# A change to a kernel

A Trainium2 kernel in raw Bass. Each change is traced through the code before it is run; then its result is given, and at the end why.

## The inputs

From the reference program:

~~~python
kernel_name = 'mk_seq_postln_d2_jaxref_r8_95e276'
~~~

The reference program's inputs, by name, type and shape:

~~~text
L0_attn_x: float32 [4, 512, 128]
L0_attn_ln_g: float32 [128]
L0_attn_ln_b: float32 [128]
L0_attn_W_h: float32 [128, 512]
L0_attn_b_h: float32 [512]
L0_attn_W_qk: float32 [128, 128]
L0_attn_b_qk: float32 [128]
L0_attn_os_gamma: float32 [4, 128]
L0_attn_os_beta: float32 [4, 128]
L0_attn_rel_emb: float32 [32, 1]
L0_attn_W_out: float32 [256, 128]
L0_attn_b_out: float32 [128]
L0_ffn_Wg: float32 [128, 8]
L0_ffn_We: float32 [8, 128, 128]
L1_attn_w_qkv: float32 [384, 128]
L1_attn_wq_map: float32 [8, 8]
L1_attn_bq_map: float32 [8]
L1_attn_wk_map: float32 [8, 8]
L1_attn_bk_map: float32 [8]
L1_attn_w_out: float32 [128, 128]
L1_ffn_bn_gamma: float32 [128]
L1_ffn_bn_beta: float32 [128]
L1_ffn_w_q: float32 [2048, 128]
L1_ffn_keys_p: float32 [8, 32, 2, 128]
L1_ffn_down: float32 [8192, 128]
L1_ffn_up: float32 [8192, 128]
~~~

## The kernel

This version passes the check below. Parts that the changes do not touch are left out, as marked.

~~~python
import itertools
from contextlib import ExitStack
import numpy as np
import concourse.bass as bass
from concourse import mybir
ALU = mybir.AluOpType
ACT = mybir.ActivationFunctionType
X = mybir.AxisListType.X
F32 = mybir.dt.float32
BF16 = mybir.dt.bfloat16
F16 = mybir.dt.float16
U32 = mybir.dt.uint32
P = 128
# ... lines 14 to 22 left out
def wait(eng, s, b, k=None):
    eng.wait_ge(s.h, s.at(b, s.per if k is None else k))
# ... lines 25 to 33 left out
def bucket_runs(group):
    row = [bucket_of(m - (group - 1)) for m in range(2 * group - 1)]
    runs, i = [], 0
    while i < len(row):
        j = i + 1
        step = row[j] - row[i] if j < len(row) and row[j] - row[i] in (0, 1) else 0
        while j < len(row) and row[j] - row[j - 1] == step:
            j += 1
        runs.append((i, j - i, row[i], step))
        i = j
    return runs
def build(nc, x, ln_g, ln_b, W_h, b_h, W_qk, b_qk, os_gamma, os_beta, rel_emb, W_out, b_out, Wg, We,
          w_qkv, wq_map, bq_map, wk_map, bk_map, w_out, bn_gamma, bn_beta, w_q, keys_p, down, up, out):
    B, N, D = x.shape
    HID = W_h.shape[1] // 2
    EC = HID // P
    GROUP = 32
    T = N // P
    E = Wg.shape[1]
    HEADS, HD = D // wq_map.shape[0], wq_map.shape[0]
    QUADS = HEADS // 4
    NH, NK, _, KD = keys_p.shape
    K = 8
    SETS = 2 * NH
    EH = NK * NK // P
    PAIRS = T // 2
    ctx = ExitStack()
    with ctx:
        def sb(name, shape, dt=F32):
            return ctx.enter_context(nc.sbuf_tensor(name, shape, dt))
        def sem(name, per=1):
            s = Sem(ctx.enter_context(nc.semaphore(name)), per)
            return s
        psum = ctx.enter_context(nc.psum_tensor("psum", [P, 8, 512], F32))
        bank = [psum[:, i, :] for i in range(8)]
        ident = sb("ident", [P, P])
# ... lines 70 to 79 left out
        wh, bh_gate, bh_v = sb("wh", [P, 2 * HID]), sb("bh_gate", [P, EC]), sb("bh_v", [P, HID])
# ... lines 81 to 83 left out
        wout0, bout = sb("wout0", [P, EC, P]), sb("bout", [P, P])
# ... lines 85 to 89 left out
        wout1, wout1_t = sb("wout1", [P, P]), sb("wout1_t", [P, P])
# ... lines 91 to 93 left out
        x3t = sb("x3t", [P, B * N])
        x3 = sb("x3", [P, B * T, P])
        bn_raw = sb("bn_raw", [P, B, 6])
        bn_mv, bn_scale = sb("bn_mv", [P, 2]), sb("bn_scale", [P, 1])
        xall = sb("xall", [P, B * T, P])
# ... lines 99 to 115 left out
        shared.B, shared.D, shared.E, shared.EC, shared.EH, shared.GROUP = B, D, E, EC, EH, GROUP
        shared.HD, shared.HEADS, shared.HID, shared.K, shared.N, shared.NH = HD, HEADS, HID, K, N, NH
        shared.NK, shared.PAIRS, shared.QUADS, shared.SETS, shared.T, shared.arrived = NK, PAIRS, QUADS, SETS, T, arrived
        shared.b_col, shared.bank, shared.bc, shared.bet, shared.bh_gate, shared.bh_v = b_col, bank, bc, bet, bh_gate, bh_v
# ... lines 120 to 125 left out
        shared.w_out, shared.w_q, shared.keys_p, shared.down, shared.up, shared.KD = w_out, w_q, keys_p, down, up, KD
        shared.bn_gamma, shared.bn_beta, shared.rel_emb, shared.x, shared.col, shared.rows = bn_gamma, bn_beta, rel_emb, x, col, rows
        shared.bout, shared.bqk_col, shared.causal, shared.down_t, shared.g_col = bout, bqk_col, causal, down_t, g_col
        shared.gam, shared.ident, shared.iota_hi, shared.iota_k, shared.iota_lo = gam, ident, iota_hi, iota_k, iota_lo
        shared.keysim, shared.map_bias, shared.minus_half, shared.out, shared.same_quad, shared.upw = keysim, map_bias, minus_half, out, same_quad, upw
        shared.wcomb, shared.we, shared.wg, shared.wh, shared.wout0, shared.wout1_t = wcomb, we, wg, wh, wout0, wout1_t
        shared.wqk, shared.x3, shared.x3t, shared.x_in, shared.xall = wqk, x3, x3t, x_in, xall
        shared.psum, shared.rel_ok = psum, loaded["rel_first"]
        layers(nc, shared)
        peer(nc, shared)
def layers(nc, v):
    B, N, D, T, E, EC, HID = v.B, v.N, v.D, v.T, v.E, v.EC, v.HID
    HEADS, HD, QUADS, GROUP = v.HEADS, v.HD, v.QUADS, v.GROUP
    bank, psum, ident, bc, arrived = v.bank, v.psum, v.ident, v.bc, v.arrived
# ... lines 140 to 145 stand in the diff
    ctx = ExitStack()
    with ctx:
        def sb(name, shape, dt=F32):
            return ctx.enter_context(nc.sbuf_tensor(name, shape, dt))
        def sem(name, per=1):
            return Sem(ctx.enter_context(nc.semaphore(name)), per)
        def xh(b, u):
            return v.x3[:, T * b + u, :]
        def normed_t(b):
            return v.x3t[:, N * b:N * b + N]
        qk_t = sb("qk_t", [P, N])
        heads_t = sb("heads_t", [P, 4, N])
        gate_t = sb("gate_t", [P, EC, N])
        val = sb("val", [P, T, HID])
        sim = sb("sim", [P, T, P])
        attn_t = sb("attn_t", [P, T, P])
# ... lines 162 to 168 stand in the diff
        gate = sb("gate", [P, T, E])
        top, topi = sb("top", [P, T, 8]), sb("topi", [P, T, 8], U32)
        kept = sb("kept", [P, T])
        iota_rows = sb("iota_rows", [P, T, E], BF16)
        logits, iota_t, chosen = (bank[6][:, T * E * k:T * E * k + T * E].rearrange("p (t e) -> p t e", t=T) for k in (0, 1, 4))
        hits = bank[6][:, 2 * T * E:4 * T * E].rearrange("p (j t e) -> p j t e", j=2, t=T)
        gate_sum = bank[6][:, 5 * T * E:5 * T * E + T]
        wexp = sb("wexp", [P, T, E])
        z2 = sb("z2", [P, T, P])
        x2 = sb("x2", [P, 2, T, P])
        x_stats, x_mv, x_rstd = sb("x_stats", [P, T, 6]), sb("x_mv", [P, T, 2]), sb("x_rstd", [P, T, 1])
        a_stats, a_mv, a_rstd = sb("a_stats", [P, T, 6]), sb("a_mv", [P, T, 2]), sb("a_rstd", [P, T, 1])
        x2t = sb("x2t", [P, N])
        pm = sb("pm", [P, T, 2 * HEADS, HD])
# ... lines 183 to 185 left out
        feat = sb("feat", [P, T, 2, HEADS, 32])
        values, vrest = sb("values", [P, T, HEADS, HD]), sb("vrest", [P, T, HEADS, HD])
        vparts = sb("vparts", [P, T, HEADS, 3, VW], BF16)
        k16 = sb("k16", [P, T, HEADS, 32], F16)
        k_t = sb("k_t", [P, T, QUADS, P], F16)
        q_hi, q_lo = sb("q_hi", [P, T, QUADS, P], F16), sb("q_lo", [P, T, QUADS, P], F16)
        s_hi, s_lo = sb("s_hi", [P, 2, 4, N], F16), sb("s_lo", [P, 2, 4, N], F16)
        ident16 = sb("ident16", [P, P], F16)
        masked0 = sb("masked0", [P, 4, N])
        masked = (masked0, feat[:, 0:2].rearrange("p t i h f -> p (t i h f)").rearrange("p (g n) -> p g n", g=4))
        sums = pe_in[:].rearrange("p r i d -> p (r i d)")[:, 0:T * HEADS * VW]\
            .rearrange("p (t h f) -> p t h f", t=T, f=VW)
        state = sb("state", [P, T - 1, QUADS, 4, VW])
        state_parts = sb("state_parts", [P, T - 1, QUADS, 4, 3, VW], BF16)
# ... lines 200 to 206 stand in the diff
        wqn, downn = sb("wqn", [P, SETS, P]), sb("downn", [P, EH, P])
        keysn, keys_t = sb("keysn", [P, 2, 2, KD]), sb("keys_t", [P, 2, 2, P])
        iota_u = sb("iota_u", [P, P])
        consts, bias_clear = sem("consts"), sem("bias_clear")
        spread_mm, maps_ok, comb_mm, comb_ok = sem("spread_mm"), sem("maps_ok"), sem("comb_mm"), sem("comb_ok")
        keys_mm, keys_ok, down_mm, down_ok = sem("keys_mm"), sem("keys_ok"), sem("down_mm", 2), sem("down_ok", 2)
        keysim_mm, bias_mm, bias_ok = sem("keysim_mm"), sem("bias_mm"), sem("bias_ok")
        x_var, x_root = sem("x_var"), sem("x_root")
        runs = bucket_runs(GROUP)
        def load_run(eng, group, run):
            pos, n, first, step = run
            src = bass.AP(v.rel_emb.tensor, v.rel_emb.offset + first, [[step, n], [1, 1]])
            v.load(eng, group, v.rel_row[pos:pos + n].rearrange("(n a) -> n a", a=1), src)
        pads, ident16_ok = sem("pads"), sem("ident16_ok")
        xh_ok, xht_mm, normed_ok = sem("xh_ok", T), sem("xht_mm"), sem("normed_ok")
        qk_mm, gate_mm, val_mm = sem("qk_mm"), sem("gate_mm", EC), sem("val_mm", 2)
        qk_ok, gate_ok, val_ok = sem("qk_ok"), sem("gate_ok", EC), sem("val_ok", 2)
# ... lines 224 to 227 left out
        outt_mm, gated_ok, out_mm = sem("outt_mm", EC), sem("gated_ok", EC), sem("out_mm")
        xres_ok, x1_ok = sem("xres_ok", 2), sem("x1_ok", T)
        x1t_mm, x1t_ok, logit_mm = sem("x1t_mm"), sem("x1t_ok"), sem("logit_mm")
        top_ok, shift_ok, found_ok, exp_ok = sem("top_ok"), sem("shift_ok"), sem("found_ok"), sem("exp_ok")
        iota_ok, choice_ok = sem("iota_ok"), sem("choice_ok")
        y_mm, y_used, x2_ok = sem("y_mm", T), sem("y_used", T), sem("x2_ok", T)
        x2t_mm, x2t_ok = sem("x2t_mm", 2), sem("x2t_ok", 2)
        qkv_mm, pm_ok, v_ok = sem("qkv_mm", T), sem("pm_ok", 2), sem("v_ok", 2)
        min_ok, neg_ok = sem("min_ok", 2), sem("neg_ok", 2)
        pos_ok, fexp_ok, feat_ok = sem("pos_ok", 2), sem("fexp_ok", 2), sem("feat_ok", 2)
        v1_ok, vrest_ok, v2_ok, v3_ok = sem("v1_ok"), sem("vrest_ok"), sem("v2_ok"), sem("v3_ok")
        twice_ok, khi_ok, k16_ok = sem("twice_ok", 2), sem("khi_ok", 2), sem("k16_ok", T)
        ft_mm, qlo_ok, qhi_ok, ft_ok = sem("ft_mm", T), sem("qlo_ok", T), sem("qhi_ok", T), sem("ft_ok", T)
        a_mm, masked_ok, shi_ok, slo_ok = sem("a_mm", 4 * T), sem("masked_ok", 4 * T), sem("shi_ok", 4 * T), sem("slo_ok", 4 * T)
# ... lines 242 to 248 stand in the diff
        own = sem("dve_own", 0)
        with nc.Block() as block:
            @block.sync
            def _(sp):
                def load_x(b):
                    sp.dma_start(v.xall[:, T * b:T * b + T, :], v.x[b].rearrange("(t p) d -> p t d", p=P))\
                        .then_inc(v.x_in[b].h, 16)
                load, col, rows = v.load, v.col, v.rows
                load_x(0)
                load(sp, "ln", v.g_col[:], col(v.ln_g))
                load(sp, "ln", v.b_col[:], col(v.ln_b))
                load(sp, "proj", v.wqk[:], v.W_qk)
                load(sp, "proj", v.wh[:], v.W_h)
                load(sp, "proj", v.bqk_col[:], col(v.b_qk))
# ... lines 263 to 274 left out
                load(sp, "out0", v.wout0[:], v.W_out.rearrange("(c p) n -> p c n", p=P))
# ... lines 276 to 283 left out
            def _(act):
# ... lines 285 to 313 left out
                def a_link(b):
                    wait(act, link_mm, b)
                    nc.scalar.copy(link[:].rearrange("p t d -> p (t d)"), bank[3][:]).then_inc(link_ok.h, 1)
                def a_kv(b):
                    wait(act, kv_mm, b)
                    nc.scalar.mul(kv[:], bank[0][:, 0:HID], 1.0 / N).then_inc(kv_ok.h, 1)
                def a_x1t(b):
                    wait(act, x1t_mm, b)
                    nc.scalar.copy(x1t[:], bank[0][:]).then_inc(x1t_ok.h, 1)
# ... lines 323 to 325 left out
                def b_x2t(b, p):
                    half = slice(2 * P * p, 2 * P * p + 2 * P)
                    act.wait_ge(x2t_mm.h, 2 * b + p + 1)
                    nc.scalar.copy(x2t[:, half], bank[7][:, half]).then_inc(x2t_ok.h, 1)
                def b_maps(b, i):
                    act.wait_ge(qkv_mm.h, T * b + 2 * i + 2)
                    q = QKV_BANK[2 * i]
                    nc.scalar.copy(pm[:, 2 * i:2 * i + 2].rearrange("p t h d -> p t (h d)"),
                                   psum[:, q:q + 2, 0:2 * P]).then_inc(pm_ok.h, 1)
                def b_values(b, i):
                    wait(act, qkv_mm, b, 2 * i + 2)
                    q = QKV_BANK[2 * i]
                    nc.scalar.copy(values[:, 2 * i:2 * i + 2],
                                   psum[:, q:q + 2, 2 * P:3 * P].rearrange("p t (h d) -> p t h d", d=HD))\
                        .then_inc(v_ok.h, 1)
                def b_value_head(b):
                    wait(act, v_ok, b)
                    nc.scalar.copy(vparts[:, :, :, 0, 0:HD], values[:]).then_inc(v1_ok.h, 1)
# ... lines 344 to 348 left out
                def b_features(b, i):
# ... lines 350 to 353 left out
                    nc.scalar.copy(feat[:, tiles, 0, :, 2 * HD:4 * HD], feat[:, tiles, 0, :, 0:2 * HD])\
                        .then_inc(twice_ok.h, 1)
                def b_value_part(b):
                    wait(act, vrest_ok, b)
                    nc.scalar.copy(vparts[:, :, :, 1, 0:HD], vrest[:]).then_inc(v2_ok.h, 1)
                def b_transposed(b, u):
# ... lines 360 to 362 left out
                    nc.scalar.copy(k_t[:, u].rearrange("p c t -> p (c t)"), bank[q + 1]).then_inc(ft_ok.h, 1)
                def b_high_scores(b, u, groups=range(4)):
                    for g in groups:
                        wait(act, masked_ok, b, 4 * u + g + 1)
                        if u >= 2 and g == 0:
                            wait(act, num_mm, b, u - 1)
                        nc.scalar.copy(s_hi[:, u % 2, g, :], masked[u % 2][:, g, :]).then_inc(shi_ok.h, 1)
                def b_state_head(b):
                    wait(act, st_ok, b)
                    nc.scalar.copy(part[0], state_flat).then_inc(st1_ok.h, 1)
                def b_state_rest(b):
                    wait(act, st_rest, b)
                    nc.scalar.copy(part[1], state_flat).then_inc(st2_ok.h, 1)
                def b_yt(b):
                    wait(act, yt_mm, b)
# ... lines 378 to 384 stand in the diff
                load, rows = v.load, v.rows
                load(act, "l1", v.wqkv[:], v.w_qkv.rearrange("(i p) d -> p i d", p=P))
                for i, (w, bias) in enumerate(((v.wq_map, v.bq_map), (v.wk_map, v.bk_map))):
                    load(act, "l1", v.maps_t[:, i, :], w.rearrange("e d -> d e"))
                    load(act, "l1", v.map_bias[:, i, :], rows(bias))
                load(act, "l1", v.wout1[:], v.w_out)
                load(act, "keys", wqn[:], v.w_q.rearrange("(s p) d -> p s d", p=P))
                load(act, "keys", keysn[:].rearrange("p a s k -> p a (s k)"),
                     v.keys_p.rearrange("(a h) k s d -> (h k) a (s d)", a=2))
                for run in runs[0:len(runs) // 2]:
                    load_run(act, "rel_first", run)
                arrived(act, "ln")
                a_normed(0)
                a_normed(1)
# ... lines 399 to 409 left out
                nc.scalar.copy(ident16[:], ident[:]).then_inc(ident16_ok.h, 1)
# ... lines 411 to 464 left out
            def _(pool):
# ... lines 466 to 470 left out
                def a_residual(b):
                    wait(pool, xh_ok, b)
                    xs = v.xall[:, T * b:T * b + T, :]
                    nc.gpsimd.tensor_tensor(xs, xs, xs, ALU.add).then_inc(xres_ok.h, 1)
                    wait(pool, xres_ok, b, 1)
                    if b == 0:
                        arrived(pool, "out0")
                    nc.gpsimd.tensor_tensor(xs, xs, bc(v.bout[:].unsqueeze(1), [P, T, P]), ALU.add)\
                        .then_inc(xres_ok.h, 1)
                def a_heads(b, h):
# ... lines 481 to 483 left out
                    nc.gpsimd.tensor_scalar(heads_t[:, h, :], qk_t[:], v.gam[:, h:h + 1], v.bet[:, h:h + 1],
                                            ALU.mult, ALU.add).then_inc(lin_ok.h, 1)
# ... lines 486 to 500 left out
                def b_low_scores(b, u, groups=range(4)):
                    if u == 0 and b + 1 < B:
                        pool.wait_ge(x1_ok.h, T * (b + 2))
# ... lines 504 to 519 left out
                nc.gpsimd.memset(v.ident[:], 0.0)
# ... lines 521 to 532 left out
                nc.gpsimd.affine_select(v.ident[:], v.ident[:], pattern=[[-1, P]], compare_op=ALU.not_equal, fill=1.0,
# ... lines 534 to 569 left out
                root(a_var, a_root, a_rstd, 0, 1)
                for p in range(2):
                    root(a_var, a_root, a_rstd, 0, 2 + p, slice(2 * p, 2 * p + 2))
                for s in range(1, B + 1):
                    a, b = s, s - 1
                    b_negative(b, 0)
                    if b > 0:
                        root(b_var, b_root, b_rstd, b - 1, 1)
# ... lines 578 to 583 left out
                    if a < B:
                        root(a_var, a_root, a_rstd, a, 1)
# ... lines 586 to 592 left out
                    if a < B:
                        for p in range(2):
                            root(a_var, a_root, a_rstd, a, 2 + p, slice(2 * p, 2 * p + 2))
                root(b_var, b_root, b_rstd, B - 1, 1)
            @block.vector
            def _(dve):
                def step(ins):
                    ins.then_inc(own.h, 1)
                    own.seen += 1
                    dve.wait_ge(own.h, own.seen)
                def spread_of(src, stats, mv, rstd, var_ok, tiles=slice(0, T)):
                    for u in range(tiles.start, tiles.stop):
                        ins = nc.vector.bn_stats(stats[:, u, :], src(u))
                    step(ins)
                    for u in range(tiles.start, tiles.stop):
                        ins = nc.vector.bn_aggr(mv[:, u, :], stats[:, u, :])
                    step(ins)
                    nc.vector.tensor_scalar(rstd[:, tiles], mv[:, tiles, 1:2], EPS, None, ALU.add).then_inc(var_ok.h, 1)
                def normal(src, dst, mv, rstd, done, tiles=slice(0, T)):
                    for u in range(tiles.start, tiles.stop):
                        nc.vector.tensor_scalar(dst(u), src(u), mv[:, u, 0:1], rstd[:, u, :], ALU.subtract, ALU.mult)\
                            .then_inc(done.h, 1)
                def a_spread(b):
                    dve.wait_ge(v.x_in[b].h, 16)
                    spread_of(lambda u: v.xall[:, T * b + u, :], x_stats, x_mv, x_rstd, x_var)
                def a_xh(b):
                    wait(dve, x_root, b)
                    normal(lambda u: v.xall[:, T * b + u, :], lambda u: xh(b, u), x_mv, x_rstd, xh_ok)
                def a_attn(b):
                    wait(dve, sim_mm, b)
                    step(nc.vector.scalar_tensor_tensor(sim[:], bank[2][:].rearrange("p (t i) -> p t i", t=T),
                                                        1.0 / GROUP, bc(v.bias_t[:].unsqueeze(1), [P, T, P]),
                                                        ALU.mult, ALU.add))
                    nc.vector.scalar_tensor_tensor(attn_t[:], sim[:], 0.0, sim[:], ALU.max, ALU.mult)\
                        .then_inc(attn_ok.h, 1)
                def a_gated(b, c):
                    wait(dve, outt_mm, b, c + 1)
# ... lines 630 to 645 stand in the diff
                        ins = nc.vector.max(top[:, u, :], logits[:, u, :])
                    ins.then_inc(top_ok.h, 1)
                    dve.wait_ge(top_ok.h, b + 1)
                    nc.vector.tensor_tensor(gate[:], logits, bc(top[:, :, 0:1], [P, T, E]), ALU.subtract)\
                        .then_inc(shift_ok.h, 1)
                    for u in range(T):
                        ins = nc.vector.max_index(topi[:, u, :], top[:, u, :], logits[:, u, :])
                    ins.then_inc(found_ok.h, 1)
                    dve.wait_ge(found_ok.h, b + 1)
                    for j in range(2):
                        ins = nc.vector.tensor_tensor(hits[:, j], iota_t, bc(topi[:, :, j:j + 1], [P, T, E]), ALU.is_equal)
                    step(ins)
                    step(nc.vector.tensor_reduce(chosen, hits.rearrange("p j t e -> p t e j"), X, ALU.add))
                def a_choice(b):
                    dve.wait_ge(exp_ok.h, b + 1)
                    nc.vector.tensor_tensor(chosen, chosen, gate[:], ALU.mult)
                    step(nc.vector.tensor_reduce(gate_sum, gate[:], X, ALU.add))
                    step(nc.vector.tensor_reduce(kept[:], chosen, X, ALU.add))
                    step(nc.vector.scalar_tensor_tensor(lsum[:], gate_sum, 1e-9, kept[:], ALU.mult, ALU.add))
                    step(nc.vector.reciprocal(lsum[:], lsum[:]))
# ... lines 666 to 668 left out
                def a_experts(b, p):
                    for e in range(E):
                        for t in range(2):
# ... lines 672 to 677 left out
                            ins = nc.vector.scalar_tensor_tensor(z2[:, u, :], src, wexp[:, u, e:e + 1],
                                                                 (z2 if e else x1)[:, u, :], ALU.mult, ALU.add)
# ... lines 680 to 684 left out
                def a_z2(b, p):
                    wait(dve, y_used, b, 2 * p + 2)
                    spread_of(lambda u: z2[:, u, :], a_stats, a_mv, a_rstd, a_var, slice(2 * p, 2 * p + 2))
                def a_x2(b, p):
                    wait(dve, a_root, b, 2 + p)
                    normal(lambda u: z2[:, u, :], lambda u: x2[:, b % 2, u, :], a_mv, a_rstd, x2_ok, slice(2 * p, 2 * p + 2))
                def b_maps(b, i):
# ... lines 692 to 695 left out
                    step(nc.vector.tensor_reduce(pmax[:, rows], half, X, ALU.max))
# ... lines 697 to 699 left out
                def b_features(b, i):
                    rows = slice(4 * HEADS * i, 4 * HEADS * (i + 1))
                    wait(dve, fexp_ok, b, i + 1)
                    step(nc.vector.tensor_reduce(psum_[:, rows], pe_in[:, rows], X, ALU.add))
                    step(nc.vector.reciprocal(prec[:, rows], psum_[:, rows]))
# ... lines 705 to 735 left out
                def b_states(b):
# ... lines 737 to 743 left out
                    step(ins)
                    for u in range(1, T - 1):
                        ins = nc.vector.tensor_tensor(state[:, u], raw[u], state[:, u - 1], ALU.add)
                        if u < T - 2:
                            step(ins)
                    ins.then_inc(st_ok.h, 1)
                def b_summed(b, u):
                    wait(dve, num_mm, b, u + 1)
                    nc.vector.tensor_reduce(
                        sums[:, u], bank[7 - u % 2][:, 0:HEADS * 3 * VW].rearrange("p (h a f) -> p h f a", a=3, f=VW),
                        X, ALU.add).then_inc(sums_ok.h, 1)
                def b_y(b):
                    wait(dve, sums_ok, b)
                    step(nc.vector.tensor_scalar(den[:], sums[:, :, :, HD], 1e-6 * SCORE_SCALE, None, ALU.max))
                    step(nc.vector.reciprocal(den[:], den[:]))
# ... lines 759 to 774 stand in the diff
                def tables():
                    dve.wait_ge(consts.h, 1)
                    dve.wait_ge(rows_clear.h, 1)
                    nc.vector.tensor_copy(iota_rows[0:1], bc(iota_u[0:1, 0:E].unsqueeze(1), [1, T, E])).then_inc(iota_ok.h, 1)
                    nc.vector.tensor_copy(v.iota_k[:], iota_u[:, 0:v.K])
                    nc.vector.tensor_copy(v.iota_hi[:], bc(iota_u[:, 0:EH].unsqueeze(2), [P, EH, 2]))
                    step(nc.vector.tensor_copy(v.iota_lo[:], bc(iota_u[:].unsqueeze(2), [P, P, 2])))
                def maps():
                    dve.wait_ge(consts.h, 4)
                    arrived(dve, "l1")
                    dve.wait_ge(spread_mm.h, 1)
                    for i in range(2):
                        ins = nc.vector.tensor_tensor(v.maps_bd[:, i], v.same8[:],
                                                      bc(bank[4][:, HD * i:HD * i + HD].unsqueeze(1), [P, HEADS, HD]),
                                                      ALU.mult)
                    ins.then_inc(maps_ok.h, 1)
                def bias_parts(i, src):
# ... lines 792 to 796 left out
                    step(nc.vector.tensor_copy(shape(head), src))
                    step(nc.vector.tensor_tensor(shape(rest), src, shape(head), ALU.subtract))
                    step(nc.vector.tensor_copy(middle, rest))
# ... lines 800 to 805 left out
                def combined():
                    dve.wait_ge(comb_mm.h, 1)
                    nc.vector.tensor_copy(v.wcomb[:], bank[5][:, 0:3 * P])
                    nc.vector.tensor_copy(v.wout1_t[:], bank[5][:, 3 * P:4 * P]).then_inc(comb_ok.h, 1)
# ... lines 810 to 821 left out
                    for c in range(2):
                        dve.wait_ge(down_mm.h, c + 1)
                        nc.vector.tensor_copy(v.down_t[:, 4 * c:4 * c + 4, :].rearrange("p c k -> p (c k)"),
                                              bank[4 + c][:]).then_inc(down_ok.h, 1)
                tables()
                for b in range(B - 1):
                    a_spread(b)
                    a_xh(b)
                arrived(dve, "proj")
                bias_parts(0, v.bh_v[:])
                a_spread(B - 1)
                maps()
                a_xh(B - 1)
                bias()
                a_attn(0)
# ... lines 837 to 843 stand in the diff
                down()
                keys()
                a_shift(0)
                a_choice(0)
                a_experts(0, 0)
                a_z2(0, 0)
                a_x2(0, 0)
                a_experts(0, 1)
                a_z2(0, 1)
                for s in range(1, B + 1):
# ... lines 854 to 861 stand in the diff
                    b_maps(b, 1)
                    if b > 0:
                        b_x3(b - 1)
                    if a < B:
                        a_attn(a)
                    b_low_keys(b, 0)
                    b_features(b, 1)
                    if b > 0:
                        b_moments(b - 1)
                    b_low_queries(b, 0)
                    if a < B:
                        a_gated(a, 0)
                    b_low_keys(b, 1)
                    b_low_queries(b, 1)
                    if a < B:
# ... lines 877 to 884 stand in the diff
                    b_masked(b, 0, (2, 3))
                    if a < B:
                        a_x1(a)
                        b_masked(b, 1, (0, 1))
                        b_states(b)
                        b_masked(b, 1, (2, 3))
                        a_shift(a)
                        b_masked(b, 2, (0, 1))
                        a_choice(a)
                        b_masked(b, 2, (2, 3))
                        b_summed(b, 0)
                        b_masked(b, 3)
                        b_summed(b, 1)
                        a_experts(a, 0)
# ... lines 899 to 901 left out
                        a_x2(a, 0)
                        b_y(b)
                        a_experts(a, 1)
                        a_z2(a, 1)
                    else:
                        b_low_scores(0)
                        b_masked(b, 1)
                        b_states(b)
                        b_low_scores(1)
                        b_masked(b, 2)
                        b_low_scores(2)
                        b_summed(b, 0)
                        b_masked(b, 3)
                        b_low_scores(3)
# ... lines 916 to 922 stand in the diff
            @block.tensor
            def _(pe):
                def a_xht(b):
                    for u in range(T):
                        wait(pe, xh_ok, b, u + 1)
                        ins = nc.tensor.transpose(bank[XHT_BANK[b]][:, P * u:P * u + P], xh(b, u), ident[:])
                    ins.then_inc(xht_mm.h, 1)
                def a_qk(b):
                    wait(pe, normed_ok, b)
                    if b:
                        wait(pe, v_ok, b - 1, 1)
                    nc.tensor.matmul(bank[1][:], v.wqk[:], normed_t(b), start=True, stop=True).then_inc(qk_mm.h, 1)
                def a_gate(b, c):
                    if c:
# ... lines 937 to 958 left out
                def a_link(b):
                    wait(pe, lin_ok, b, 1)
                    wait(pe, val_ok, b)
                    for u in range(T):
                        q = slice(P * u, P * u + P)
                        ins = nc.tensor.transpose(bank[3][:, q], heads_t[:, 3, q], ident[:])
# ... lines 965 to 970 left out
                                               start=(u == 0), stop=(u == T - 1))
                    ins.then_inc(kv_mm.h, 1)
                def a_outt(b, c):
                    wait(pe, attn_ok, b)
                    wait(pe, gate_ok, b)
                    for u in range(T):
                        nc.tensor.matmul(bank[OUTT_BANK[c]][:, P * u:P * u + P], val[:, u, P * c:P * c + P],
                                         attn_t[:, u, :], start=(u == 0), stop=False, skip_group_check=True)
                def a_outt_linear(b, c):
                    wait(pe, lin_ok, b)
                    wait(pe, kv_ok, b)
                    nc.tensor.matmul(bank[OUTT_BANK[c]][:], kv[:, P * c:P * c + P], heads_t[:, 1, :], start=False,
                                     stop=True, skip_group_check=True).then_inc(outt_mm.h, 1)
                def a_out(b):
# ... lines 985 to 992 stand in the diff
                        wait(pe, x1_ok, b, u + 1)
                        ins = nc.tensor.transpose(bank[0][:, P * u:P * u + P], x1[:, u, :], ident[:])
                    ins.then_inc(x1t_mm.h, 1)
                def a_logits(b):
                    wait(pe, x1t_ok, b)
                    if b:
                        wait(pe, st_ok, b - 1)
                    else:
                        pe.wait_ge(keys_ok.h, 1)
                        pe.wait_ge(iota_ok.h, 1)
                    nc.tensor.matmul(iota_t, ones16[:], iota_rows[:], start=True, stop=True)
                    for u in range(T):
                        ins = nc.tensor.matmul(logits[:, u], x1t[:, P * u:P * u + P], v.wg[:], start=True, stop=True)
                    ins.then_inc(logit_mm.h, 1)
# ... lines 1007 to 1016 left out
                def b_x2t(b, p):
                    if b and p == 0:
                        wait(pe, sums_ok, b - 1, 3)
                    for u in (2 * p, 2 * p + 1):
                        wait(pe, x2_ok, b, u + 1)
                        ins = nc.tensor.transpose(bank[7][:, P * u:P * u + P], x2[:, b % 2, u, :], ident[:])
# ... lines 1023 to 1033 left out
                def b_transposes(b, u):
# ... lines 1035 to 1038 left out
                    elif u == 1:
                        if b:
                            wait(pe, x3t_ok, b - 1)
# ... lines 1042 to 1047 left out
                    for c in range(QUADS):
                        nc.tensor.transpose(bank[q][:, P * c:P * c + P],
                                            feat[:, u, 0, 4 * c:4 * c + 4, :].rearrange("p h f -> p (h f)"),
                                            ident[:])
# ... lines 1052 to 1107 left out
                            h, q = 4 * c + g, slice(P * c, P * c + P)
                            at = 3 * VW * h
                            nc.tensor.matmul(o[:, at:at + 2 * VW], s_lo[:, u % 2, g, q],
                                             vparts[:, u, h, 0:2, :].rearrange("p a f -> p (a f)"),
                                             start=first, stop=False, skip_group_check=True)
                            first = False
                            ins = nc.tensor.matmul(o[:, at:at + 3 * VW], s_hi[:, u % 2, g, q],
                                                   vparts[:, u, h].rearrange("p a f -> p (a f)"),
                                                   start=False, stop=True, skip_group_check=True)
                    ins.then_inc(num_mm.h, 1)
                def b_z3(b):
                    wait(pe, y_ok, b)
                    for u in range(T):
                        ins = nc.tensor.transpose(bank[6][:, P * u:P * u + P], y[:, u, :], ident[:])
# ... lines 1122 to 1134 stand in the diff
                    for i in range(2):
                        mm = nc.tensor.matmul(bank[4][:, HD * i:HD * i + HD], v.spread[:], v.maps_t[:, i, :],
                                              start=True, stop=True)
                    mm.then_inc(spread_mm.h, 1)
                def combine():
                    pe.wait_ge(maps_ok.h, 1)
                    for i in range(2):
                        nc.tensor.matmul(bank[5][:, P * i:P * i + P], v.wqkv[:, i, :],
                                         v.maps_bd[:, i].rearrange("p h e -> p (h e)"), start=True, stop=True)
                    nc.tensor.transpose(bank[5][:, 2 * P:3 * P], v.wqkv[:, 2, :], ident[:])
                    nc.tensor.transpose(bank[5][:, 3 * P:4 * P], v.wout1[:], ident[:]).then_inc(comb_mm.h, 1)
                def bias():
                    arrived(pe, "hankel")
                    pe.wait_ge(maps_ok.h, 1)
                    nc.tensor.matmul(bank[4][:, 2 * GROUP:3 * GROUP], v.flip[:], v.hankel[:], start=True, stop=True)\
                        .then_inc(bias_mm.h, 1)
                def keys():
                    arrived(pe, "keys")
                    for a in range(2):
                        for s in range(2):
                            mm = nc.tensor.transpose(bank[6][:, P * (2 * a + s):P * (2 * a + s) + P], keysn[:, a, s, :],
                                                     ident[:])
                    mm.then_inc(keys_mm.h, 1)
                def down(half):
# ... lines 1159 to 1162 left out
                    for c in range(EH // 2):
                        mm = nc.tensor.transpose(bank[4 + half][:, P * c:P * c + P], downn[:, 4 * half + c, :], ident[:])
# ... lines 1165 to 1190 left out
                for c in range(EC):
# ... lines 1192 to 1215 left out
                for s in range(1, B + 1):
# ... lines 1217 to 1273 left out
                    b_z3(b)
                b_x3t(B - 1)
def peer(nc, v):
    B, N, T, NH, NK, K, SETS, EH = v.B, v.N, v.T, v.NH, v.NK, v.K, v.SETS, v.EH
    bank, ident, bc, arrived = v.bank, v.ident, v.bc, v.arrived
# ... lines 1279 to 1289 left out
    with ctx:
        def sb(name, shape, dt=F32):
            return ctx.enter_context(nc.sbuf_tensor(name, shape, dt))
        def sem(name, per=1):
            return Sem(ctx.enter_context(nc.semaphore(name)), per)
# ... lines 1295 to 1298 left out
        xn = sb("xn", [P, N])
# ... lines 1300 to 1338 left out
        with nc.Block() as block:
# ... lines 1340 to 1348 left out
            def _(pool):
                def candidates(u):
# ... lines 1351 to 1354 left out
                    nc.gpsimd.tensor_tensor(
                        cand[:, u % 2, :, 0:HEAD].rearrange("p h (r c) -> p h r c", r=TOP),
                        bc(rows[:, :, 0:TOP].unsqueeze(3), [P, NH, TOP, K]),
                        bc(columns.unsqueeze(2), [P, NH, TOP, K]), ALU.add)
                    nc.gpsimd.tensor_tensor(
                        cand[:, u % 2, :, HEAD:].rearrange("p h (r c) -> p h r c", c=SIDE),
                        bc(rows[:, :, TOP:K].unsqueeze(3), [P, NH, K - TOP, SIDE]),
                        bc(columns[:, :, 0:SIDE].unsqueeze(2), [P, NH, K - TOP, SIDE]), ALU.add).then_inc(cand_ok.h, 1)
# ... lines 1363 to 1394 left out
            def _(act):
                def normed(b):
                    if b:
                        wait(act, ksim_mm, T * b - 1)
                    nc.scalar.activation(xn[:], v.x3t[:, N * b:N * b + N], ACT.Identity, bias=bn_shift[:],
                                         scale=v.bn_scale[:]).then_inc(xn_ok.h, 1)
                def key_scores(u):
# ... lines 1402 to 1404 left out
                    nc.scalar.copy(keysims[:, u % 4].rearrange("p s k -> p (s k)"), bank[6][:]).then_inc(ksim_ok.h, 1)
# ... lines 1406 to 1411 left out
                def side_numbers(u):
# ... lines 1413 to 1415 left out
                    nc.scalar.copy(side_f[:, u % 4].rearrange("p i r h -> p i h r"),
# ... lines 1417 to 1422 left out
                def decoded(p):
# ... lines 1424 to 1430 left out
                    nc.scalar.copy(w_t[:], bank[1][:, P:2 * P]).then_inc(dec_ok.h, 1)
# ... lines 1432 to 1440 left out
                def normal(p):
                    act.wait_ge(shift_ok.h, p + 1)
                    if p >= 2:
                        wait(act, stored[p % 2], p // 2 - 1)
                    for t in range(2):
                        ins = nc.scalar.activation(o4[:, p % 2, t], bank[0][:, P * t:P * t + P], ACT.Identity,
                                                   bias=shift4[:, p % 2, t], scale=rstd[:, p % 2, t])
                    ins.then_inc(o4_ok.h, 1)
                nc.scalar.copy(ident_h[:], ident[:])
                nc.scalar.mul(ident_row[:], ident[:], float(NK)).then_inc(ident_ok.h, 1)
                nc.scalar.copy(iota_f[:], v.iota_lo[:, :, 0])
# ... lines 1452 to 1457 left out
                for p in range(-1, PAIRS):
# ... lines 1459 to 1471 left out
                    if p >= 1:
                        normal(p - 1)
# ... lines 1474 to 1484 left out
                normal(PAIRS - 1)
            @block.vector
            def _(dve):
                def step(ins):
                    ins.then_inc(own.h, 1)
                    own.seen += 1
                    dve.wait_ge(own.h, own.seen)
# ... lines 1492 to 1500 left out
                def second_choice(u):
# ... lines 1502 to 1504 left out
                    step(ins)
# ... lines 1506 to 1509 left out
                def rows_columns(p):
                    wait(dve, best_ok, 2 * p + 1)
                    nc.vector.tensor_scalar(place[:, 0], best_i[:], 3, None, ALU.logical_shift_right)
                    step(nc.vector.tensor_scalar(place[:, 1], best_i[:], 1, None, ALU.logical_shift_right))
                    step(nc.vector.scalar_tensor_tensor(rc16[:, :, 0], place[:, 1], float(HEAD // SIDE - TOP), place[:, 0],
                                                        ALU.subtract, ALU.max))
                    nc.vector.scalar_tensor_tensor(ahead_of[:, 0], rc16[:, :, 0], -float(K), best_i[:], ALU.mult, ALU.add)
                    step(nc.vector.scalar_tensor_tensor(ahead_of[:, 1], rc16[:, :, 0], -float(SIDE), best_i[:], ALU.mult,
                                                        ALU.add))
# ... lines 1519 to 1534 left out
                def one_hots(p):
# ... lines 1536 to 1539 left out
                    nc.vector.scalar_tensor_tensor(lo_last[:], hi_t[:, last], -float(P), number[:, last], ALU.mult, ALU.add)\
                        .then_inc(lo_last_ok.h, 1)
                    nc.vector.scalar_tensor_tensor(w_lo[:], w_t[:], WEIGHT_SCALE, w_hi[:], ALU.mult, ALU.subtract)
                    nc.vector.scalar_tensor_tensor(lo_t[:], hi_t[:, 0:P - LB], -float(P), number[:, 0:P - LB], ALU.mult, ALU.add)
                    step(nc.vector.tensor_tensor(
# ... lines 1545 to 1573 left out
                def residual(p):
# ... lines 1575 to 1577 left out
                    step(ins)
                    for t in range(2):
                        ins = nc.vector.bn_aggr(mv[:, p % 2, t], stats[:, t, :])
                    step(ins)
                    nc.vector.tensor_scalar(shift4[:, p % 2], mv[:, p % 2, :, 0:1], -1.0, None, ALU.mult)
                    nc.vector.tensor_scalar(rstd[:, p % 2], mv[:, p % 2, :, 1:2], EPS, None, ALU.add).then_inc(var_ok.h, 1)
# ... lines 1584 to 1586 left out
                nc.vector.tensor_scalar(bn_inv[:], v.bn_mv[:, 1:2], EPS, None, ALU.add).then_inc(bn_var.h, 1)
                nc.vector.tensor_copy(iota_r[:], bc(v.iota_k[:].unsqueeze(2), [P, K, HK]))
                nc.vector.tensor_scalar(iota_hi4[:], v.iota_hi[:], HI_BASE, None, ALU.add).then_inc(tables.h, 1)
# ... lines 1590 to 1620 left out
            def _(pe):
# ... lines 1622 to 1628 left out
                def hidden(b, c):
# ... lines 1630 to 1633 left out
                    nc.tensor.matmul(bank[H_BANK(b, c)][:], v.down_t[:, c, :], v.x3t[:, N * b:N * b + N],
                                     start=True, stop=True).then_inc(h_mm.h, 1)
                def decoded(p):
# ... lines 1637 to 1649 left out
                    nc.tensor.transpose(bank[1][:, P:2 * P], weight[:].rearrange("p t k -> p (t k)"), ident[:])\
# ... lines 1651 to 1668 left out
                def outputs(p):
# ... lines 1670 to 1672 left out
                    for t in range(2):
# ... lines 1674 to 1676 left out
                        ins = nc.tensor.matmul(bank[0][:, P * t:P * t + P], ident[:], v.x3[:, 2 * p + t, :],
# ... lines 1678 to 1728 left out
~~~

## The check

Each version is built for the chip and then run in the instruction-level simulator with its race detector on. The run must end, and the outputs must be finite and agree with the reference within bounds. A version can fail by a data race, a semaphore race, a deadlock, NaN or inf, wrong values, a read of memory that it has not written, or a refusal by the build. The simulator fills memory that was never written with NaN and refuses most reads of bytes that still belong to an earlier tile.

## Change 1, to the kernel above

~~~diff
--- before.py
+++ after.py
@@ -140,6 +140,7 @@
     VW = HD + 1
     Y_BANK = (2, 0, 4, 2)
     QKV_BANK = (0, 1, 4, 5)
+    X3T_BANK = (6,) * (B - 1) + (7,)
     S_BANK = ((4, 5, 4, 5),) * (B - 1) + ((4, 5, 0, 1),)
     OUTT_BANK = (1, 2)
     XHT_BANK = (0, 7, 7, 7)
@@ -162,7 +163,6 @@
         link = sb("link", [P, T, P])
         kv = sb("kv", [P, HID])
         gated_t = sb("gated_t", [P, EC, N])
-        z = sb("z", [P, T, P])
         x1 = sb("x1", [P, T, P])
         x1t = sb("x1t", [P, N])
         lsum = sb("lsum", [P, T])
@@ -200,7 +200,7 @@
         part = [state_parts[:, :, :, :, i, :].rearrange("p t c g f -> p (t c g) f") for i in range(3)]
         state_flat = state[:].rearrange("p t c g f -> p (t c g) f")
         den = sb("den", [P, T, HEADS])
-        y, yt, z3 = sb("y", [P, T, P]), sb("yt", [P, N]), sb("z3", [P, T, P])
+        y, yt = sb("y", [P, T, P]), sb("yt", [P, N])
         b_stats, b_mv, b_rstd = sb("b_stats", [P, T, 6]), sb("b_mv", [P, T, 2]), sb("b_rstd", [P, T, 1])
         ones16, bias_rows = sb("ones16", [P, P], BF16), sb("bias_rows", [P, 2, HID], BF16)
         KD, SETS, NH, NK, EH = v.KD, v.SETS, v.NH, v.NK, v.EH
@@ -242,7 +242,7 @@
         sums_ok, slo_last_ok = sem("sums_ok", T), sem("slo_last_ok")
         st1_ok, st_rest, st2_ok, st3_ok = sem("st1_ok"), sem("st_rest"), sem("st2_ok"), sem("st3_ok")
         st_mm, st_ok, num_mm, y_ok = sem("st_mm"), sem("st_ok"), sem("num_mm", T), sem("y_ok")
-        yt_mm, yt_ok, z3_mm, z3_ok = sem("yt_mm"), sem("yt_ok"), sem("z3_mm"), sem("z3_ok")
+        yt_mm, yt_ok, z3_mm = sem("yt_mm"), sem("yt_ok"), sem("z3_mm")
         x3_ok, x3t_mm, x3t_ok, bn_ok = sem("x3_ok", T), sem("x3t_mm"), sem("x3t_ok"), sem("bn_ok")
         a_var, a_root = sem("a_var", 3), sem("a_root", 3)
         b_var, b_root = sem("b_var"), sem("b_root")
@@ -378,7 +378,7 @@
                     nc.scalar.copy(yt[:], bank[6]).then_inc(yt_ok.h, 1)
                 def b_x3t(b):
                     wait(act, x3t_mm, b)
-                    nc.scalar.copy(v.x3t[:, N * b:N * b + N], bank[6][:]).then_inc(x3t_ok.h, 1)
+                    nc.scalar.copy(v.x3t[:, N * b:N * b + N], bank[X3T_BANK[b]][:]).then_inc(x3t_ok.h, 1)
                 def key_products():
                     act.wait_ge(keysim_mm.h, 2)
                     nc.scalar.copy(v.keysim[:].rearrange("p s k -> p (s k)"), bank[6][:]).then_inc(keys_ok.h, 1)
@@ -630,16 +630,12 @@
                     wait(dve, gate_ok, b, c + 1)
                     nc.vector.tensor_tensor(gated_t[:, c, :], gate_t[:, c, :], bank[OUTT_BANK[c]][:], ALU.mult)\
                         .then_inc(gated_ok.h, 1)
-                def a_z(b):
+                def a_z_spread(b):
                     wait(dve, out_mm, b)
-                    wait(dve, xres_ok, b)
-                    step(nc.vector.tensor_tensor(z[:], bank[3][:].rearrange("p (t d) -> p t d", t=T),
-                                                 v.xall[:, T * b:T * b + T, :], ALU.add))
-                def a_z_spread(b):
-                    spread_of(lambda u: z[:, u, :], a_stats, a_mv, a_rstd, a_var)
+                    spread_of(lambda u: bank[3][:, P * u:P * u + P], a_stats, a_mv, a_rstd, a_var)
                 def a_x1(b):
                     wait(dve, a_root, b, 1)
-                    normal(lambda u: z[:, u, :], lambda u: x1[:, u, :], a_mv, a_rstd, x1_ok)
+                    normal(lambda u: bank[3][:, P * u:P * u + P], lambda u: x1[:, u, :], a_mv, a_rstd, x1_ok)
                 def a_shift(b):
                     wait(dve, logit_mm, b)
                     for u in range(T):
@@ -759,16 +755,12 @@
                     nc.vector.tensor_tensor(y[:].rearrange("p t (h d) -> p t h d", d=HD), sums[:, :, :, 0:HD],
                                             bc(den[:].unsqueeze(3), [P, T, HEADS, HD]), ALU.mult)\
                         .then_inc(y_ok.h, 1)
-                def b_z3(b):
+                def b_z3_spread(b):
                     wait(dve, z3_mm, b)
-                    nc.vector.tensor_tensor(z3[:], x2[:, b % 2], bank[6].rearrange("p (t d) -> p t d", t=T), ALU.add)\
-                        .then_inc(z3_ok.h, 1)
-                def b_z3_spread(b):
-                    wait(dve, z3_ok, b)
-                    spread_of(lambda u: z3[:, u, :], b_stats, b_mv, b_rstd, b_var)
+                    spread_of(lambda u: bank[6][:, P * u:P * u + P], b_stats, b_mv, b_rstd, b_var)
                 def b_x3(b):
                     wait(dve, b_root, b)
-                    normal(lambda u: z3[:, u, :], lambda u: v.x3[:, T * b + u, :], b_mv, b_rstd, x3_ok)
+                    normal(lambda u: bank[6][:, P * u:P * u + P], lambda u: v.x3[:, T * b + u, :], b_mv, b_rstd, x3_ok)
                 def b_moments(b):
                     wait(dve, x3t_ok, b)
                     nc.vector.bn_stats(v.bn_raw[:, b, :], v.x3t[:, N * b:N * b + N]).then_inc(bn_ok.h, 1)
@@ -837,7 +829,6 @@
                 bias_parts(1, bc(v.map_bias[:].unsqueeze(2), [P, 2, HEADS, HD]))
                 a_gated(0, 0)
                 a_gated(0, 1)
-                a_z(0)
                 a_z_spread(0)
                 combined()
                 a_x1(0)
@@ -854,8 +845,6 @@
                     a, b = s, s - 1
                     b_maps(b, 0)
                     a_x2(b, 1)
-                    if b > 0:
-                        b_z3(b - 1)
                     b_features(b, 0)
                     if b > 0:
                         b_z3_spread(b - 1)
@@ -877,8 +866,6 @@
                         a_gated(a, 1)
                     b_low_queries(b, 2)
                     b_low_queries(b, 3)
-                    if a < B:
-                        a_z(a)
                     b_masked(b, 0, (0, 1))
                     if a < B:
                         a_z_spread(a)
@@ -916,7 +903,6 @@
                         for u in range(1, T):
                             b_summed(b, u)
                         b_y(b)
-                b_z3(B - 1)
                 b_z3_spread(B - 1)
                 b_x3(B - 1)
                 b_moments(B - 1)
@@ -985,8 +971,12 @@
                     wait(pe, gated_ok, b)
                     for u in range(T):
                         for c in range(EC):
-                            ins = nc.tensor.matmul(bank[3][:, P * u:P * u + P], gated_t[:, c, P * u:P * u + P],
-                                                   v.wout0[:, c, :], start=(c == 0), stop=(c == EC - 1))
+                            nc.tensor.matmul(bank[3][:, P * u:P * u + P], gated_t[:, c, P * u:P * u + P],
+                                             v.wout0[:, c, :], start=(c == 0), stop=False)
+                        if u == 0:
+                            wait(pe, xres_ok, b)
+                        ins = nc.tensor.matmul(bank[3][:, P * u:P * u + P], ident[:], v.xall[:, T * b + u, :],
+                                               start=False, stop=True)
                     ins.then_inc(out_mm.h, 1)
                 def a_x1t(b):
                     for u in range(T):
@@ -1122,13 +1112,15 @@
                     ins.then_inc(yt_mm.h, 1)
                     wait(pe, yt_ok, b)
                     for u in range(T):
-                        ins = nc.tensor.matmul(bank[6][:, P * u:P * u + P], yt[:, P * u:P * u + P], v.wout1_t[:],
-                                               start=True, stop=True)
+                        nc.tensor.matmul(bank[6][:, P * u:P * u + P], yt[:, P * u:P * u + P], v.wout1_t[:],
+                                         start=True, stop=False)
+                        ins = nc.tensor.matmul(bank[6][:, P * u:P * u + P], ident[:], x2[:, b % 2, u, :],
+                                               start=False, stop=True)
                     ins.then_inc(z3_mm.h, 1)
                 def b_x3t(b):
                     for u in range(T):
-                        wait(pe, x3_ok, b, u + 1)
-                        ins = nc.tensor.transpose(bank[6][:, P * u:P * u + P], v.x3[:, T * b + u, :], ident[:])
+                        wait(pe, x3_ok, b, u + 1 if b == B - 1 else T)
+                        ins = nc.tensor.transpose(bank[X3T_BANK[b]][:, P * u:P * u + P], v.x3[:, T * b + u, :], ident[:])
                     ins.then_inc(x3t_mm.h, 1)
                 def spread_maps():
                     arrived(pe, "l1")
~~~

### Trace

1. Hunks in order.
 - Adds `X3T_BANK`, which is 6 for b < B-1 and 7 for b = B-1.
 - Drops SBUF tensors `z` and `z3`, and semaphore `z3_ok`.
 - ACT `b_x3t` reads `bank[X3T_BANK[b]]`.
 - DVE `a_z` goes; `a_z_spread` takes over `wait(dve, out_mm, b)`. It and `a_x1` read bank 3.
 - DVE `b_z3` goes; `b_z3_spread` waits `z3_mm`. It and `b_x3` read bank 6.
 - The calls of `a_z` and `b_z3` go from prologue, loop and tail.
 - PE `a_out` adds an `ident` by `xall` matmul per tile, with a wait on `xres_ok` at u = 0.
 - PE `b_z3` adds an `ident` by `x2[:, b % 2, u, :]` matmul per tile.
 - PE `b_x3t` waits `T` instead of u+1 except for the last b, and writes `X3T_BANK[b]`.

2. Arithmetic of `a_out`. Tile u gets c = 0 with start, the remaining c without, then `ident.T @ xall[:, T*b+u, :]` with `start=False, stop=True`. That adds xall, as the old vector add did. The start of tile 1 clears the written-bits of all bank 3. The Trainium skill's PSUM page says such a matmul clears bits, not data, over the 2 KiB bank. Tile 0's three-step sum is finished by then and MATMULs complete in program order, so columns 0:128 keep their values. The groups are sequential, never two open at once. Operands are fp32 [128,128] in SBUF and the output is 128 columns of one bank: legal.

3. Is xall final when the PE reads it? The Pool adds xs to itself, increments, waits, adds `bout`, increments. `xres_ok` has per = 2, so `wait(pe, xres_ok, b)` uses the default count 2 of batch b, met only by both increments. The wait stands before the first identity matmul and the PE queue covers u = 1..3. The old reader waited on the same count. Later batches use other slices `T*b:T*b+T`. The read is ordered.

4. Could the new PE wait close a cycle? `a_residual(b)` needs `xh_ok` and, for b = 0, the arrival of `out0`. Its Pool call site is left out. It must have preceded `root(a_var, a_root, a_rstd, a, 1)`, since that root needs `a_var`, which followed the old DVE wait on `xres_ok`. Printed Pool work ahead of that root is `b_negative(b, 0)` and the b-1 root, fed by DVE work placed before `a_z_spread(a)`. `b_low_scores(b, 0)` waits for `x1_ok` of the next batch, so it must come after the root. Nothing printed ahead of the residual needs `out_mm` of the same batch. No cycle appears.

5. Life of bank 3. Formerly it was free after `a_z`; now it is read until the fourth tensor_scalar of `a_x1`. Which PE write follows? `a_x1t(b)` waits `x1_ok` u+1 for every u up to T, so anything on the PE queue after it is behind all four reads.
 - `a_logits(b)` waits `x1t_ok`, so the expert products in `Y_BANK` 2/3 are safe.
 - `a_link(b+1)` needs the next batch's heads, which follow `a_qk(b+1)`; that waits `v_ok` of batch b, whose maps come from x2 of batch b, which depends on x1.
 - In the prologue `combine` writes bank 5, `down` 4 and 5, `keys` 6: no overlap with bank 3.
 - Attention scores use 4, 5 (0, 1 at the end) and the numerators 7 and 6.
 The banks of `b_transposes(b, 2)` and (b, 3) are in left-out lines, as are those of the state products; the latter are tied to bank 6 by the `st_ok` wait in `a_logits`. Those lines show no conflict and are not guessed at.

6. ACT against DVE on bank 3: `a_link` copies bank 3 before `link_ok`, and the kv result feeds `a_outt_linear`, then `gated_ok`, then `a_out`. That copy precedes the new reads. Vector reads of fp32 PSUM with `bn_stats` and `tensor_scalar` are legal; each has one PSUM tensor input, with `mv` and `rstd` as SBUF scalars.

7. `b_z3`: the first product starts, the identity product stops, one increment after u = 3. Is x2 written? `b_x2t(b, p)` on the same queue waited `x2_ok` for all four tiles. Is it overwritten early? `a_x2(b+2, 0)` reuses the slot. With b = 0 it runs at s = 2, and in that trip `b_z3_spread(0)` waits `z3_mm` earlier on DVE. At s = 1, `a_x2(1, 0)` goes to slot 1. At s = 3, slot 1 is guarded by `b_z3_spread(1)`. The new cross-engine write-after-read is closed by that wait.

8. Life of bank 6. For b < B-1, `b_x3t` now waits `x3_ok` at T before its first transpose, so all four DVE reads are finished before bank 6 is overwritten; u+1 would have collided with tile 1's read. `b_transposes` at u = 1 waits `x3t_ok` of b-1, covering the subsequent bank 6 reuse. `b_x2t` uses bank 7. The bank for u = 0 lies in left-out lines.

9. Last batch: transposes go to bank 7 while DVE reads bank 6 tile by tile. Different banks cannot collide. Bank 7's latest readers before them are `b_summed` at u = 0 and 2; `b_y` waits all `sums_ok`, and `b_z3` waits `y_ok`, so they are done. The ACT reader follows the same table. With B = 4 (four entries in `XHT_BANK`) the table is (6, 6, 6, 7).

10. Removed waits. `z3_ok` ordered only DVE's own z3 write with its read, and z3 is gone; `z3_mm` replaces it. The step in `a_z` protected z, also gone. `spread_of` still steps after `bn_stats` and after `bn_aggr`. Do `a_stats` and `a_mv` meet new hazards? Their users remain in the same DVE order, and `a_root` guards `rstd`.

11. Moving the wait on `z3_mm` behind `b_features(b, 0)` delays DVE only: that function needs `fexp_ok` of batch b, and the old loop already had it before `b_z3_spread`. `b_y(b-1)` is finished in the prior trip, so the PE can produce z3.

12. Weighing: no printed line yields a race, a cycle or a wrong sum. The riskiest new access is the long read of bank 6 by `b_x3` against the transposes; `wait(pe, x3_ok, b, ... T)` and bank 7 for the last batch close it. The residue is a hidden PE writer of bank 3 or 6 inside the longer lifetimes. The forecast is a pass.

Verdict before the run: it passes the check (chance of passing: 86 in 100).

### Result

The version passed the check.

## Why change 1 passed

A near version failed with a data race:

~~~text
PsumBankConflict: PSUM bank conflict (core 0): PE WRITE(psum) and the earlier DVE READ(psum) both use PSUM bank 6, partitions 0-31, and nothing orders them: the earlier instruction is DVE instruction #311 and engine PE is only synchronized with DVE instructions through #308.
[cut]
~~~

From that version to this one:

~~~diff
--- before.py
+++ after.py
@@ -141,4 +141,5 @@
     Y_BANK = (2, 0, 4, 2)
     QKV_BANK = (0, 1, 4, 5)
+    X3T_BANK = (6,) * (B - 1) + (7,)
     S_BANK = ((4, 5, 4, 5),) * (B - 1) + ((4, 5, 0, 1),)
     OUTT_BANK = (1, 2)
@@ -378,5 +379,5 @@
                 def b_x3t(b):
                     wait(act, x3t_mm, b)
-                    nc.scalar.copy(v.x3t[:, N * b:N * b + N], bank[6][:]).then_inc(x3t_ok.h, 1)
+                    nc.scalar.copy(v.x3t[:, N * b:N * b + N], bank[X3T_BANK[b]][:]).then_inc(x3t_ok.h, 1)
                 def key_products():
                     act.wait_ge(keysim_mm.h, 2)
@@ -1119,6 +1120,6 @@
                 def b_x3t(b):
                     for u in range(T):
-                        wait(pe, x3_ok, b, u + 1)
-                        ins = nc.tensor.transpose(bank[6][:, P * u:P * u + P], v.x3[:, T * b + u, :], ident[:])
+                        wait(pe, x3_ok, b, u + 1 if b == B - 1 else T)
+                        ins = nc.tensor.transpose(bank[X3T_BANK[b]][:, P * u:P * u + P], v.x3[:, T * b + u, :], ident[:])
                     ins.then_inc(x3t_mm.h, 1)
                 def spread_maps():
~~~

Removing `z3` makes bank 6 itself the source of `b_z3_spread` and of `b_x3`, whose `normal` issues T `tensor_scalar` reads, each raising `x3_ok` by one. The easiest break is PE `b_x3t`, which transposes as those reads finish. In the near version it waited `u + 1` and wrote `bank[6]`, so after one increment PE could write tile 0's columns while DVE still read the later tiles from the same bank.

The message shows this: a PE write and an earlier DVE read on bank 6, with PE synchronized through #308 and the read at #311. The gap of three fits T - 1 unfinished reads if T is 4, so the pair is likely the first transpose and the last `normal` read.

Two printed lines close it: `wait(pe, x3_ok, b, u + 1 if b == B - 1 else T)` holds PE until all reads end, and `X3T_BANK` sends the last batch to bank 7, where the overlap stays but the banks differ. ACT's copy uses the same table.

The deciding rule, in the message and the Trainium skill's PSUM page, is that ordering goes by bank and quadrant, so disjoint columns do not help. In the kernel before the change, the reads came from SBUF `z3`, and the bank 6 read finished before `x3_ok`.

On a chip. No chip run of this version is shown, and a pass in the simulator leaves that open.

The trace in hindsight. The forecast was right. Steps 8 and 9 decided it: the T wait for earlier batches and bank 7 for the last, the lines by which the near version differs. Step 8's "u+1 would have collided with tile 1's read" agrees with the message, which names a later read still.

In step 7, `a_x2(b+2, 0)` with b = 0 is `a_x2(2, 0)`, called as `a_x2(a, 0)` with a = s = 2, so that trip is right, and "At s = 1, `a_x2(1, 0)` goes to slot 1" is right too.

Steps 4, 5 and 8 rested partly on left-out lines: the Pool call site of `a_residual` and the banks of `b_transposes`. The pass settles those doubts for the simulator only.

To carry over. When a change makes a vector step read PSUM directly instead of an SBUF copy, check that every later writer of that bank and quadrant on another engine waits for the last read, not for the tile it needs, or writes another bank.
